# A change to a kernel

A Trainium2 kernel in raw Bass. Each change is traced through the code before it is run; then its result is given, and at the end why.

## The inputs

The reference program's inputs, by name, type and shape:

~~~text
L0_attn_x: float32 [4, 1024, 256]
L0_attn_W0: float32 [256, 256]
L0_attn_A_init: float32 [256, 8]
L0_attn_B_init: float32 [8, 256]
L0_attn_log_lr: float32 [256]
L0_attn_Wq: float32 [256, 256]
L0_attn_Wk: float32 [256, 256]
L0_attn_Wv: float32 [256, 256]
L0_attn_Wo: float32 [256, 256]
L0_attn_Wg: float32 [256, 256]
L0_attn_ln_g: float32 [256]
L0_attn_ln_b: float32 [256]
L0_attn_ls_g: float32 [256]
L0_ffn_gate_w: float32 [16, 256]
L0_ffn_Wg: float32 [16, 512, 256]
L0_ffn_Wu: float32 [16, 512, 256]
L0_ffn_Wd: float32 [16, 256, 512]
L0_ffn_Ws_g: float32 [512, 256]
L0_ffn_Ws_u: float32 [512, 256]
L0_ffn_Ws_d: float32 [256, 512]
L1_attn_gamma: float32 [256]
L1_attn_beta: float32 [256]
L1_attn_Wq: float32 [256, 1024]
L1_attn_Wkv: float32 [256, 2048]
L1_attn_Wo: float32 [1024, 256]
L1_ffn_Wr: float32 [8, 256]
L1_ffn_br: float32 [8]
L1_ffn_Wl1: float32 [8, 256, 1024]
L1_ffn_bl1: float32 [8, 1024]
L1_ffn_Wl2: float32 [8, 512, 256]
L1_ffn_bl2: float32 [8, 256]
L1_ffn_biases_N: float32 [8]
~~~

## The kernel

This version passes the check below. Parts that the changes do not touch are left out, as marked.

~~~python
from contextlib import ExitStack
import numpy as np
import concourse.bass as bass
from concourse import mybir
F32 = mybir.dt.float32
F32R = mybir.dt.float32r
I32 = mybir.dt.int32
U32 = mybir.dt.uint32
ALU = mybir.AluOpType
ACT = mybir.ActivationFunctionType
AX = mybir.AxisListType.X
ds = bass.ds
P = 128
B, T, C = 4, 1024, 256
N = B * T
NT = N // P
KC = C // P
CH = 512
NCH = N // CH
TC = CH // P
RANK = 8
EPS = 1e-5
ONE = 1
E0, F0 = 16, 512
CAP = 2 * T // E0
KF = F0 // P
HEADS, DH = 16, 64
INNER = HEADS * DH
PAIRS = HEADS // 2
TB = T // P
QKV = 3 * 2 * DH
SCALE = DH ** -0.5
E1, H1, TOP = 8, 512, 2
# ... lines 34 to 39 stand in the diff
        self.base, self.turn, self.k = 0, None, 0
    def loop(self, turn, per_turn):
        self.base, self.turn, self.per_turn, self.k = self.base + self.k, turn, per_turn, 0
    def end(self, turns):
        assert self.k == self.per_turn, (self.k, self.per_turn)
        self.base, self.turn, self.k = self.base + turns * self.per_turn, None, 0
    def done(self, ins):
        ins.then_inc(self.sem, 1)
        self.k += 1
    def wait(self):
        at = self.base + self.k
        self.eng.wait_ge(self.sem, (at if self.turn is None else self.turn * self.per_turn + at) + ONE)
class Scope:
# ... lines 53 to 55 left out
    def sb(self, name, cols, dt=F32, rows=P):
        return self.ctx.enter_context(self.nc.sbuf_tensor(f"{self.name}_{name}", [rows, cols], dt))
    def banks(self):
        ps = self.ctx.enter_context(self.nc.psum_tensor(f"{self.name}_ps", [P, 8 * CH], F32))
        self.all_banks = ps[:, :]
        return [ps[:, i * CH:(i + 1) * CH] for i in range(8)]
    def sem(self, name, software=False):
        assert not self.started
        self.from_one.append(not software)
        self.held.append(self.nc.alloc_semaphore(f"{self.name}_{name}"))
        return self.held[-1]
    def start(self):
        self.started = True
        engines = (self.nc.gpsimd, self.nc.vector, self.nc.scalar, self.nc.tensor, self.nc.sync)
        for i, sem in enumerate(x for x, one in zip(self.held, self.from_one) if one):
            engines[i % len(engines)].sem_inc(sem, ONE)
# ... lines 72 to 76 left out
    def sems(self, name, n=2, software=False):
        return [self.sem(f"{name}{i}", software) for i in range(n)]
# ... lines 79 to 82 left out
class Norm:
    def __init__(self, s, name):
        self.stats = s.sb(name + "_stats", NT * 6)
        self.mean, self.var, self.rstd, self.t, self.u, self.std = (s.sb(f"{name}_{x}", NT) for x in ("mean", "var", "rstd", "t", "u", "std"))
        self.var_ready, self.std_ready = s.sem(name + "_var_ready"), s.sem(name + "_std_ready")
# ... lines 88 to 115 left out
def normalize(nc, name, d, first):
    with ExitStack() as ctx:
# ... lines 118 to 121 left out
        ident = s.sb("ident", P)
# ... lines 123 to 126 left out
        xT = d.xnT if first else None
# ... lines 128 to 132 left out
        ps = s.banks()
        consts = s.sem("consts")
        x_in = s.sems("x_in", 8)
        dve_steps = s.sem("dve_steps")
        x_added = s.sem("x_added")
        loaded, squashed, gated = s.sems("loaded"), s.sems("squashed"), s.sems("gated")
        stage_ready = s.sems("stage_ready")
        turned_ps = s.sems("turned_ps")
        turned_sb = s.sems("turned_sb")
        stored = s.sems("stored")
        log_ps, log_sb = s.sems("log_ps"), s.sems("log_sb")
        x_stored = s.sem("x_stored")
        logs_stored = s.sem("logs_stored")
        H = NCH // 2
        s.start()
        with nc.Block() as block:
            @block.sync
            def _(sp):
                sp.dma_start(ident[:, :], d.ident).then_inc(consts, 16)
                sp.dma_start(gate_w[:, :], d.gate_w[name]).then_inc(consts, 16)
                sp.dma_start(gain[:, :], d.gain[name]).then_inc(consts, 16)
                sp.dma_start(off[:, :], d.off[name]).then_inc(consts, 16)
                for g in range(NCH):
                    sp.dma_start(tiles(x[:, g * TC * C:(g + 1) * TC * C]), rows_of(d.x, g)).then_inc(x_in[g], 16)
# ... lines 157 to 179 left out
                for u in range(2):
                    sp.wait_ge(stored[u], 16 * H * (1 if first else 1 + KC) + ONE)
# ... lines 182 to 184 left out
            def _(dve):
                st = Steps(dve, dve_steps)
                if first:
                    for g in range(NCH):
                        dve.wait_ge(x_in[g], 16 + ONE)
                        for t in range(g * TC, (g + 1) * TC):
                            st.done(dve.bn_stats(nx.stats[:, t * 6:t * 6 + 6], x[:, t * C:(t + 1) * C]))
                else:
                    for g in range(NCH):
                        dve.wait_ge(x_in[g], 16 + ONE)
                    with dve.Fori(0, H) as i:
                        st.loop(i, 2 * (2 + TC))
                        for u in range(2):
# ... lines 198 to 205 left out
                            for t in range(TC):
                                ins = dve.bn_stats(nx.stats[:, ds(i * (2 * TC * 6) + (u * TC + t) * 6, 6)],
# ... lines 208 to 213 left out
                with dve.Fori(0, H) as i:
                    st.loop(i, 2 * 2 * TC)
                    for u in range(2):
                        dve.wait_ge(turned_ps[u], KC * i + ONE)
                        dve.wait_ge(stored[u], 16 * i + ONE)
                        for t in range(TC):
                            at = i * (2 * TC) + (u * TC + t)
                            ins = dve.tensor_scalar(stage[u][:, t * C:(t + 1) * C], x[:, ds(at * C, C)],
# ... lines 222 to 225 left out
                        for t in range(TC):
                            at = i * (2 * TC) + (u * TC + t)
# ... lines 228 to 238 left out
                with dve.Fori(0, H) as i:
                    st.loop(i, 2 * TC)
                    for u in range(2):
                        dve.wait_ge(turned_ps[u], KC * H + KC * i + ONE)
                        dve.wait_ge(stored[u], 16 * H + ONE)
                        for t in range(TC):
                            at = i * (2 * TC) + (u * TC + t)
# ... lines 246 to 251 left out
            def _(pe):
                pe.wait_ge(consts, 64 + ONE)
                def turn(i, u, sweep):
                    pe.wait_ge(stage_ready[u], i + 1 + sweep * H + ONE)
                    for c in range(KC):
                        pe.wait_ge(turned_sb[u], KC * (i + sweep * H) + ONE)
                        for t in range(TC):
                            last = pe.transpose(ps[2 * u + c][:, t * P:(t + 1) * P],
                                                stage[u][:, t * C + c * P:t * C + (c + 1) * P], ident[:, :])
                        last.then_inc(turned_ps[u], 1)
                with pe.Fori(0, H) as i:
                    for u in range(2):
# ... lines 264 to 266 left out
                        for c in range(KC):
                            src = turned[u][:, c * CH:(c + 1) * CH]
# ... lines 269 to 275 left out
            def _(act):
# ... lines 277 to 283 left out
                with act.Fori(0, H) as i:
                    for u in range(2):
                        act.wait_ge(log_ps[u], i + ONE)
                        for c in range(KC):
                            act.wait_ge(turned_ps[u], KC * i + c + 1 + ONE)
                            act.activation(turned[u][:, c * CH:(c + 1) * CH], ps[2 * u + c], ACT.Copy).then_inc(turned_sb[u], 1)
# ... lines 290 to 292 left out
                        act.activation(logT[:, ds(i * (2 * CH) + u * CH, CH)], ps[4 + u][0:n_exp, :], ACT.Copy).then_inc(log_sb[u], 1)
                nh.root(act)
                act.wait_ge(consts, 64 + ONE)
                with act.Fori(0, H) as i:
                    for u in range(2):
                        if not first:
                            act.wait_ge(stored[u], 16 * H + 16 * KC * i + ONE)
                        for c in range(KC):
                            act.wait_ge(turned_ps[u], KC * H + KC * i + c + 1 + ONE)
                            dst = d.hT[:, ds(i * (2 * CH) + c * N + u * CH, CH)] if first else turned[u][:, c * CH:(c + 1) * CH]
                            act.activation(dst, ps[2 * u + c], ACT.Identity, scale=gain[:, c:c + 1], bias=off[:, c:c + 1]).then_inc(turned_sb[u], 1)
def bcast(ap, n):
    return ap.unsqueeze(2).to_broadcast([ap.shape[0], ap.shape[1], n])
def first_layer(nc, d):
    with ExitStack() as ctx:
# ... lines 308 to 316 left out
        ident = s.sb("ident", P)
# ... lines 318 to 327 left out
        hid = [s.sb(f"hid{f}", CH) for f in range(KF)]
        xr = [s.sb(f"xr{u}", TC * C) for u in range(2)]
        z_st = [s.sb(f"z{u}", TC * C) for u in range(2)]
        ps = s.banks()
        consts, router_in = s.sem("consts"), s.sem("router_in")
        prep, prep_ps = s.sem("prep"), s.sem("prep_ps")
        lr_exp = s.sem("lr_exp")
        rt_ps, rt_dve, rt_act, rows_ps, rows_sb = (s.sem(x) for x in ("rt_ps", "rt_dve", "rt_act", "rows_ps", "rows_sb"))
        picked, picks_ps = s.sem("picked"), s.sem("picks_ps")
        k_ps, v_ps, y_ps, q_ps, g_ps, o_ps, ffn_ps, dn_ps = (s.sem(x) for x in ("k_ps", "v_ps", "y_ps", "q_ps", "g_ps", "o_ps", "ffn_ps", "dn_ps"))
        k_done, y_done, th_done, gel_done, dn_done = (s.sem(x) for x in ("k_done", "y_done", "th_done", "gel_done", "dn_done"))
        v_read, q_read, o_done, hid_done, s_done = (s.sem(x) for x in ("v_read", "q_read", "o_done", "hid_done", "s_done"))
        dve_steps = s.sem("dve_steps")
        xr_in, s_made, s_out, z_out = s.sems("xr_in"), s.sems("s_made"), s.sems("s_out"), s.sems("z_out")
        z_made = s.sems("z_made")
# ... lines 343 to 345 left out
        with nc.Block() as block:
            @block.sync
            def _(sp):
                sp.dma_start(logT[:, :], d.logT["n0"]).then_inc(router_in, 16)
                sp.dma_start(ident[:, :], d.ident).then_inc(router_in, 16)
                for dst, src in ((a_t, d.w["A"]), (b_t, d.w["B"]), (w0, d.w["W0"]), (wo, d.w["Wo"]), (ls, d.w["ls"]),
                                 (lr_at, d.w["lr"]), (wk, d.w["Wk"]), (wv, d.w["Wv"]), (sg, d.w["Ws_g"]), (su, d.w["Ws_u"]),
                                 (sd, d.w["Ws_d"]), (wq, d.w["Wq"]), (wg, d.w["Wg"]), (pos, d.pos), (row0, d.row0)):
                    sp.dma_start(dst[:, :], src).then_inc(consts, 16)
# ... lines 355 to 367 left out
            def _(pe):
                pe.wait_ge(router_in, 32 + ONE)
                for t in range(NT):
                    b, j = t // TB, t % TB
                    at = (j * B + b) * E0
                    last = pe.transpose(ps[4][:, at:at + E0], logT[:, t * P:(t + 1) * P], ident[0:E0, 0:E0])
                last.then_inc(rt_ps, 1)
                pe.wait_ge(consts, 16 * N_CONST + ONE)
# ... lines 376 to 389 left out
                with pe.Fori(0, HB) as i:
                    for u in range(2):
# ... lines 392 to 396 left out
                        def up(f):
# ... lines 398 to 410 left out
                        pe.wait_ge(hid_done, 4 * g + ONE)
# ... lines 412 to 415 left out
                        pe.wait_ge(hid_done, 4 * g + 1 + ONE)
# ... lines 417 to 420 left out
                        for c in range(KC):
                            pe.wait_ge(y_done, 2 * g + c + 1 + ONE)
                            project(ps[c], wg, c, xn, g_ps)
                        pe.wait_ge(hid_done, 4 * g + 2 + ONE)
                        up(3)
                        pe.wait_ge(hid_done, 4 * g + 4 + ONE)
# ... lines 427 to 443 left out
                pe.transpose(ps[4][:, B * E0:2 * B * E0], picks_w[:, :], ident[0:B * E0, 0:B * E0]).then_inc(picks_ps, 1)
# ... lines 445 to 479 left out
            def _(dve):
# ... lines 481 to 494 left out
                for k in range(KC):
                    ins = dve.scalar_tensor_tensor(out=wo[:, k * C:(k + 1) * C], in0=wo[:, k * C:(k + 1) * C], scalar=0.5,
# ... lines 497 to 505 left out
                with dve.Fori(0, HB) as i:
                    st.loop(i, 2 * (2 * 3 + 4 * KC) + KC)
                    for u in range(2):
# ... lines 509 to 512 left out
                        def pick(r):
                            st.done(dve.max(best[:, :], work[:, :]))
                            st.wait()
                            at = i * 32 + (u * 2 + r) * 8
# ... lines 517 to 541 left out
                        for c in range(KC):
                            dve.wait_ge(q_ps, 2 * g + c + 1 + ONE)
                            ins = dve.scalar_tensor_tensor(out=t_sb[c][:, :], in0=ps[2 + c], scalar=lr_at[:, c:c + 1],
# ... lines 545 to 574 left out
def experts(nc, d):
    with ExitStack() as ctx:
        s = Scope(nc, "ex", ctx)
        wg, wu, wd = ([s.sb(f"{n}{u}", w) for u in range(2)] for n, w in (("wg", KC * F0), ("wu", KC * F0), ("wd", KF * C)))
        ident = s.sb("ident", P)
        rows = [s.sb(f"rows{u}", B, I32) for u in range(2)]
        xg = [s.sb(f"xg{u}", B * C) for u in range(2)]
        xT = [[s.sb(f"xT{u}{c}", B * CAP) for c in range(KC)] for u in range(2)]
        gel = [s.sb(f"gel{j}", B * CAP) for j in range(2)]
        hid = [s.sb(f"hid{f}", B * CAP) for f in range(KF)]
        eo = [s.sb(f"eo{u}", B * C) for u in range(2)]
        ps = s.banks()
        consts, picked, go, added = s.sem("consts"), s.sem("picked"), s.sem("go"), s.sem("added")
        w_in, gathered, scattered = s.sems("w_in"), s.sems("gathered", software=True), s.sems("scattered", software=True)
        t_ps, xt_done, ffn_ps, gel_done, hid_done, dn_ps, eo_done = (s.sem(x) for x in ("t_ps", "xt_done", "ffn_ps", "gel_done", "hid_done", "dn_ps", "eo_done"))
        HE = E0 // 2
        s.start()
        with nc.Block() as block:
            @block.sync
            def _(sp):
                sp.dma_start(ident[:, :], d.ident).then_inc(consts, 16)
                def load(e, u):
                    sp.dma_start(wg[u][:, :], d.w["eg"][ds(e * P, P), :]).then_inc(w_in[u], 16)
                    sp.dma_start(wu[u][:, :], d.w["eu"][ds(e * P, P), :]).then_inc(w_in[u], 16)
                    sp.dma_start(wd[u][:, :], d.w["ed"][ds(e * P, P), :]).then_inc(w_in[u], 16)
# ... lines 600 to 640 left out
            def _(pe):
                def turn(i, u):
                    e = i * 2 + u
                    pe.wait_ge(gathered[u], 16 * B * (i + 1))
                    pe.wait_ge(xt_done, KC * e + ONE)
                    for c in range(KC):
                        for b in range(B):
                            last = pe.transpose(ps[c][:, b * P:(b + 1) * P], xg[u][:, b * C + c * P:b * C + (c + 1) * P], ident[:, :])
                        last.then_inc(t_ps, 1)
# ... lines 650 to 676 left out
            def _(act):
                def turned(e, u):
                    for c in range(KC):
                        act.wait_ge(t_ps, KC * e + c + 1 + ONE)
                        act.activation(xT[u][c][:, :], ps[c], ACT.Copy).then_inc(xt_done, 1)
# ... lines 682 to 694 left out
            def _(dve):
                with dve.Fori(0, HE) as i:
                    for u in range(2):
                        e = i * 2 + u
                        for f in range(KF):
                            dve.wait_ge(gel_done, KF * e + f + 1 + ONE)
                            dve.tensor_tensor(out=hid[f][:, :], in0=gel[f % 2][:, :], in1=ps[3 + 2 * (f % 2)], op=ALU.mult).then_inc(hid_done, 1)
                        dve.wait_ge(added, e + ONE)
                        for b in range(B):
                            if b % 2 == 0:
                                dve.wait_ge(dn_ps, 2 * e + b // 2 + 1 + ONE)
                            dve.tensor_scalar(eo[u][:, b * C:(b + 1) * C], ps[6 + b // 2][:, (b % 2) * C:(b % 2 + 1) * C],
                                              d.slot_w[:, ds(b * E0 + e, 1)], None, ALU.mult).then_inc(eo_done, 1)
# ... lines 708 to 710 left out
QW = 2 * P
# ... lines 712 to 757 left out
def attention(nc, d):
    with ExitStack() as ctx:
# ... lines 760 to 764 left out
        ident = s.sb("ident", P)
# ... lines 766 to 777 left out
        ps = s.banks()
        ring = [ps[4], ps[5], ps[7]]
        def scores(n):
            at = n % 2 * 2 * CH
            return s.all_banks[:, at:at + (n // 2 + 1) * P]
        consts, bf_done = s.sem("consts"), s.sem("bf_done")
        h_in, y_out = s.sem("h_in"), s.sem("y_out")
        w_in = s.sems("w_in")
        qkv_read, rot_done, hi_done, lo_done = (s.sem(x) for x in ("qkv_read", "rot_done", "hi_done", "lo_done"))
        s_ps, max_done, exp_done, inv_done, norm_done = (s.sem(x) for x in ("s_ps", "max_done", "exp_done", "inv_done", "norm_done"))
        full, read = s.sems("full", RING), s.sems("read", RING)
        o_ps, o_done = s.sem("o_ps"), s.sem("o_done")
        y_staged, y_zero = s.sem("y_staged"), s.sem("y_zero")
        zeros_made, slots_zeroed = s.sem("zeros_made"), s.sem("slots_zeroed")
# ... lines 792 to 795 left out
        def run(eng, act_on, end=lambda b: None):
            act_on(FIRST_PLAN[0], -1, -1, 1)
            with eng.Fori(0, B - 1) as b:
                with eng.Fori(0, PAIRS // 2) as i:
                    for u in range(2):
                        act_on(BOTH[0], b * PAIRS + (i * 2 + u), i * 2 + u, u)
                end(b)
            it = (B - 1) * PAIRS
            with eng.Fori(0, PAIRS // 2 - 1) as i:
                for u in range(2):
                    act_on(BOTH[0], i * 2 + (it + u), i * 2 + u, u)
            act_on(BOTH[0], it + PAIRS - 2, PAIRS - 2, 0)
            act_on(LAST[0], it + PAIRS - 1, PAIRS - 1, 1)
            end(B - 1)
# ... lines 810 to 818 left out
        with nc.Block() as block:
            @block.sync
            def _(sp):
                for dst, src in ((ident, d.ident), (mask, d.mask), (wo, d.w["wo1"]), (cos, d.cos), (sin, d.sin)):
                    sp.dma_start(dst[:, :], src).then_inc(consts, 16)
                def open_sequence(b):
                    for c in range(KC):
                        sp.dma_start(h[:, c * T:(c + 1) * T], d.hT1[c * P:(c + 1) * P, ds(b * T, T)]).then_inc(h_in, 16)
                    sp.wait_ge(h_in, (b + 1) * (16 * KC) + ONE)
                    for u in range(2):
                        sp.dma_start(w[u][:, :], d.w["qkv"][u * P:(u + 1) * P, :]).then_inc(w_in[u], 16)
                def other_weights(b):
                    with sp.Fori(0, PAIRS // 2 - 1) as i:
                        for u in range(2):
                            sp.wait_ge(qkv_read, (b * PAIRS + (i * 2 + u + 1)) * TB + ONE)
                            sp.dma_start(w[u][:, :], d.w["qkv"][ds(i * (2 * P) + (2 + u) * P, P), :]).then_inc(w_in[u], 16)
                def store(b):
                    sp.wait_ge(y_staged, b + 1 + ONE)
                    sp.dma_start(d.y[ds(b * T, T), :].rearrange("(t p) c -> p t c", p=P), tiles(y_stage[:, :], TB)).then_inc(y_out, 16)
                open_sequence(0)
                sp.wait_ge(zeros_made, 1 + ONE)
                for j in range(ZERO_PARTS):
                    sp.dma_start(d.xd[j * TB * P:(j + 1) * TB * P, :].rearrange("(p r) c -> p (r c)", p=P), y_stage[:, :]).then_inc(slots_zeroed, 16)
# ... lines 842 to 849 left out
                sp.wait_ge(y_out, 16 * B + ONE)
            @block.tensor
            def _(pe):
                pe.wait_ge(consts, 16 * 5 + ONE)
# ... lines 854 to 856 left out
                def act_on(plan, it, pr, u):
                    r, nx = ring_uses(plan, it), it + 1
                    last_x = max([at for what, _, at in plan if what == "X"], default=0) + 1
                    for kind, n, use in plan:
                        if kind == "A":
                            if n == 0:
                                pe.wait_ge(w_in[1 - u], (it + u) * 8 + 16 + ONE)
# ... lines 864 to 869 left out
                        elif kind == "X":
# ... lines 871 to 874 left out
                            for t in range(4):
                                src = part(4 * half + t, m if m < 2 else 2 + (m - 2) // 2, int(m in (3, 5)))
# ... lines 877 to 925 left out
            def _(act):
                act.wait_ge(consts, 16 * 5 + ONE)
                act.activation(ident_b[:, :], ident[:, :], ACT.Copy).then_inc(bf_done, 1)
                act.activation(mask_b[:, :], mask[:, :], ACT.Copy).then_inc(bf_done, 1)
                def act_on(plan, it, pr, u):
                    r = ring_uses(plan, it)
                    def high(n):
                        act.wait_ge(rot_done, (it + 1) * TB + n + 1 + ONE)
                        x4 = rot[n % 2][:, :].rearrange("p (m c) -> p m c", m=4).unsqueeze(2).to_broadcast([P, 4, 2, DH])
                        act.activation(tile_parts(n)[:, :, 0:3:2, :].bitcast(F32R), x4, ACT.Copy).then_inc(hi_done, 1)
# ... lines 936 to 939 left out
                    for kind, n, use in plan:
# ... lines 941 to 947 left out
                        elif kind in "TU":
# ... lines 949 to 954 left out
                            dst = pT[quarter][n % 2][:, k0 * QW:k1 * QW].rearrange("p (k c) -> p k c", c=QW)[:, :, q * P:(q + 1) * P]
                            act.activation(dst, ring[bank][:, 0:(k1 - k0) * P].rearrange("p (k c) -> p k c", c=P), ACT.Copy).then_inc(read[bank], 1)
# ... lines 957 to 961 left out
                        elif kind == "X":
# ... lines 963 to 965 left out
                            dst = qT[1 - u][m] if m < 2 else kT[1 - u][(m - 2) // 2][m % 2]
                            act.activation(dst[:, half * CH:(half + 1) * CH], ring[bank], ACT.Copy).then_inc(read[bank], 1)
                        elif kind == "V":
                            act.wait_ge(o_ps, 4 * it + n + 1 + ONE)
                            act.activation(oT[:, n * QW:(n + 1) * QW], ps[6][:, 0:QW], ACT.Copy).then_inc(o_done, 1)
# ... lines 971 to 992 left out
            def _(dve):
                dve.wait_ge(consts, 16 * 5 + ONE)
                dve.memset(y_stage[:, :], 0.0).then_inc(zeros_made, 1)
                dve.memset(y[:, :], 0.0).then_inc(y_zero, 1)
                def end(b):
# ... lines 998 to 1003 left out
                    dve.wait_ge(y_out, b * 16 + ONE)
# ... lines 1005 to 1055 left out
def route(nc, d):
    with ExitStack() as ctx:
        s = Scope(nc, "rt", ctx)
        W = NT * E1
        ident, before, ones = s.sb("ident", P), s.sb("before", P), s.sb("ones", P)
        logT = s.sb("logT", N, rows=E1)
        br, bias, rank = s.sb("br", E1), s.sb("bias", E1), s.sb("rank", E1)
# ... lines 1063 to 1066 left out
        both, tot, run_ = s.sb("both", W), s.sb("tot", W), s.sb("run", W)
# ... lines 1068 to 1070 left out
        cnt, cnt_i, til, end, off = s.sb("cnt", E1), s.sb("cnt_i", E1, I32), s.sb("til", E1), s.sb("end", E1), s.sb("off", E1)
        eid = [s.sb(f"eid{j}", SLOT_TILES) for j in range(2)]
        slot_f = s.sb("slot_f", TOP * NT)
        ps = s.banks()
        consts, log_in, xn_in = s.sem("consts"), s.sem("log_in"), s.sem("xn_in")
        tok_ps, less_max, expd, masks, counted, steps, slots_done = (s.sem(x) for x in (
            "tok_ps", "less_max", "expd", "masks", "counted", "steps", "slots_done"))
        sent = s.sem("sent", software=True)
        def te(ap):
            return ap[:, :].rearrange("p (t e) -> p t e", e=E1)
        def et(ap):
            return ap[:, :].rearrange("p (e t) -> p e t", t=NT)
        def over_t(ap):
            return ap[:, :].unsqueeze(1).to_broadcast([P, NT, E1])
        s.start()
        with nc.Block() as block:
            @block.sync
            def _(sp):
                sp.dma_start(logT[:, :], d.logT["n1"]).then_inc(log_in, 16)
# ... lines 1090 to 1096 stand in the diff
                pool.wait_ge(xn_in, 16 + ONE)
                pool.wait_ge(slots_done, 1 + ONE)
                for k in range(TOP):
                    for t in range(NT):
                        pool.indirect_dma_start(out=d.xd, out_offset=bass.IndirectOffsetOnAxis(ap=d.tok_slot[:, k * NT + t:k * NT + t + 1], axis=0),
                                                in_=xn[:, t * C:(t + 1) * C], in_offset=None).then_inc(sent, 16)
                pool.wait_ge(sent, 16 * TOP * NT)
            @block.tensor
            def _(pe):
                pe.wait_ge(log_in, 16 + ONE)
                pe.wait_ge(consts, 16 * 6 + ONE)
                for t in range(NT):
                    last = pe.transpose(ps[0][:, t * E1:(t + 1) * E1], logT[:, t * P:(t + 1) * P], ident[0:E1, 0:E1])
# ... lines 1110 to 1118 left out
            def _(dve):
# ... lines 1120 to 1124 left out
                dve.wait_ge(consts, 16 * 6 + ONE)
# ... lines 1126 to 1129 left out
                dve.tensor_tensor(out=te(w), in0=te(sc), in1=bcast(top[:, :], E1), op=ALU.subtract).then_inc(less_max, 1)
# ... lines 1131 to 1159 left out
                do(dve.tensor_tensor_scan(out=end[:, :], data0=line[:, 0:E1], data1=til[:, :], initial=0.0, op0=ALU.mult, op1=ALU.add))
# ... lines 1161 to 1164 left out
                do(dve.tensor_tensor(out=te(slot), in0=ps[1][:, 0:W].rearrange("p (t e) -> p t e", e=E1),
                                     in1=run_[:, :].rearrange("p (e t) -> p t e", t=NT), op=ALU.add))
                do(dve.tensor_tensor(out=te(slot), in0=te(slot), in1=over_t(off), op=ALU.add))
                for k in range(TOP):
                    do(dve.tensor_tensor(out=tmp[:, :], in0=slot[:, :], in1=m[k][:, :], op=ALU.mult))
                    do(dve.tensor_reduce(out=slot_f[:, k * NT:(k + 1) * NT], in_=te(tmp), axis=AX, op=ALU.add))
                do(dve.tensor_copy(d.tok_slot[:, :], slot_f[:, :]))
                dve.wait_ge(steps, st.k + ONE)
                dve.nop().then_inc(slots_done, 1)
                do(dve.memset(eid[0][:, :], 0.0))
                for e in range(E1 - 1):
                    do(dve.scalar_tensor_tensor(out=eid[(e + 1) % 2][:, :], in0=tile_no[:, :], scalar=end[:, e:e + 1], in1=eid[e % 2][:, :],
                                                op0=ALU.is_ge, op1=ALU.add))
                do(dve.tensor_copy(d.tile_expert[:, :], eid[(E1 - 1) % 2][:, :]))
# ... lines 1179 to 1311 stand in the diff
        s = Scope(nc, "fin", ctx)
        y = [[s.sb(f"y{u}{k}", TC * C) for k in range(TOP)] for u in range(2)]
        x, a, th = ([s.sb(f"{n}{u}", TC * C) for u in range(2)] for n in ("x", "a", "th"))
        loaded, z_done, th_done, out_done, stored = (s.sems(x) for x in ("loaded", "z_done", "th_done", "out_done", "stored"))
        gathered = s.sems("gathered", software=True)
        steps = s.sem("steps")
        s.start()
        with nc.Block() as block:
            @block.gpsimd
            def _(pool):
                for g in range(NCH):
                    u = g % 2
                    pool.wait_ge(th_done[u], g // 2 + ONE)
                    pool.wait_ge(stored[u], 16 * (g // 2) + ONE)
                    for t in range(TC):
                        for k in range(TOP):
                            at = k * NT + g * TC + t
                            pool.indirect_dma_start(out=y[u][k][:, t * C:(t + 1) * C], out_offset=None, in_=d.yd,
                                                    in_offset=bass.IndirectOffsetOnAxis(ap=d.tok_slot[:, at:at + 1], axis=0)).then_inc(gathered[u], 16)
            @block.sync
            def _(sp):
                with sp.Fori(0, NCH // 2) as i:
# ... lines 1334 to 1349 left out
            def _(dve):
                st = Steps(dve, steps)
                with dve.Fori(0, NCH // 2) as i:
                    st.loop(i, 2 * (TC + 2))
                    for u in range(2):
                        dve.wait_ge(gathered[u], 16 * TC * TOP * (i + 1))
                        for t in range(TC):
                            cols = slice(t * C, (t + 1) * C)
                            st.done(dve.tensor_scalar(y[u][0][:, cols], y[u][0][:, cols], d.tok_w[:, ds(i * (2 * TC) + u * TC + t, 1)], None, ALU.mult))
                        st.wait()
                        for t in range(TC):
                            cols = slice(t * C, (t + 1) * C)
                            ins = dve.scalar_tensor_tensor(out=y[u][1][:, cols], in0=y[u][1][:, cols],
                                                           scalar=d.tok_w[:, ds(i * (2 * TC) + u * TC + t + NT, 1)],
                                                           in1=y[u][0][:, cols], op0=ALU.mult, op1=ALU.add)
                        ins.then_inc(z_done[u], 1)
# ... lines 1366 to 1376 left out
def build(nc, d):
# ... lines 1378 to 1380 left out
    d.logT = {"n0": scratch("logT_n0", [E0, N]), "n1": scratch("logT_n1", [E1, N])}
    d.s, d.z, d.x2, d.y = (scratch(n, [N, C]) for n in ("s_rows", "z_rows", "x2_rows", "y_rows"))
    d.hT1 = scratch("hT1_cols", [C, N])
    d.xd, d.yd = scratch("slot_in", [SLOTS, C]), scratch("slot_out", [SLOTS, C])
    with ExitStack() as kept:
        k = Scope(nc, "kept0", kept)
        d.slot_row, d.slot_w = k.sb("slot_row", E0 * B, I32), k.sb("slot_w", E0 * B)
        with ExitStack() as wide:
            w = Scope(nc, "wide", wide)
            d.xnT, d.hT = w.sb("xnT", KC * N), w.sb("hT", KC * N)
            normalize(nc, "n0", d, True)
            first_layer(nc, d)
        experts(nc, d)
    normalize(nc, "n1", d, False)
    attention(nc, d)
    with ExitStack() as kept:
        k = Scope(nc, "kept1", kept)
        d.tok_slot, d.tok_w = k.sb("tok_slot", TOP * NT, I32), k.sb("tok_w", TOP * NT)
# ... lines 1399 to 1406 stand in the diff
            moe(nc, d)
        combine(nc, d)
def kernel(**inputs):
    from concourse import bacc
    from concourse.bass_utils import run_bass_kernel_spmd
    def cols(a):
        rows, m = a.shape
        return a.reshape(rows // P, P, m).transpose(1, 0, 2).reshape(P, rows // P * m)
    def each(a):
        return np.concatenate([cols(m) for m in a], 1)
    def every(a):
        return np.broadcast_to(a.reshape(1, -1), (P, a.size))
    v = {n: np.asarray(a) for n, a in inputs.items()}
    a0, f0, a1, f1 = ({n[len(p):]: a for n, a in v.items() if n.startswith(p)} for p in ("L0_attn_", "L0_ffn_", "L1_attn_", "L1_ffn_"))
    w = {
        "A": a0["A_init"].T, "B": a0["B_init"], "W0": cols(a0["W0"]), "Wo": cols(a0["Wo"].T), "ls": every(a0["ls_g"]),
        "lr": cols(a0["log_lr"][:, None]), "Wk": cols(a0["Wk"].T), "Wv": cols(a0["Wv"].T), "Wq": cols(a0["Wq"].T), "Wg": cols(a0["Wg"].T),
        "Ws_g": cols(f0["Ws_g"].T), "Ws_u": cols(f0["Ws_u"].T), "Ws_d": cols(f0["Ws_d"].T),
# ... lines 1425 to 1431 stand in the diff
    w["qkv"] = np.concatenate([cols(np.concatenate([m[:, p * 2 * DH:(p + 1) * 2 * DH] for m in three], 1)) for p in range(PAIRS)])
    freq = (1.0 / 10000.0 ** (np.arange(0, DH, 2, dtype=np.float32) / DH)).astype(np.float32)
    angle = (np.arange(T, dtype=np.float32)[:, None] * freq[None]).astype(np.float64)
    def rotary(lo, hi, heads):
        head = np.concatenate([lo, hi], 1)
        return each([np.concatenate([head * SCALE] * heads + [head] * heads, 1)[t * P:(t + 1) * P] for t in range(TB)]).astype(np.float32)
    tables = {
        "ident": np.eye(P, dtype=np.float32),
        "pos": every((1.0 / (1.0 + 0.1 * np.log(np.arange(1, T + 1, dtype=np.float64)))).astype(np.float32)),
        "row0": (np.arange(B * E0) // E0 * T).astype(np.float32)[:, None],
        "cos": rotary(np.cos(angle), np.cos(angle), 1), "sin": rotary(-np.sin(angle), np.sin(angle), 2),
        "mask": np.triu(np.full((P, P), -3e38, np.float32), 1),
        "before": np.triu(np.ones((P, P), np.float32), 1),
        "rank": every(np.arange(E1, 0, -1, dtype=np.float32)),
        "tile_no": every(np.arange(SLOT_TILES, dtype=np.float32)),
# ... lines 1447 to 1449 left out
    def given(name, a):
        arrays["in_" + name] = a = np.ascontiguousarray(a)
# ... lines 1452 to 1459 left out
    d.ident, d.pos, d.row0, d.cos, d.sin, d.mask = t["ident"], t["pos"], t["row0"], t["cos"], t["sin"], t["mask"]
    d.before, d.rank, d.tile_no = t["before"], t["rank"], t["tile_no"]
# ... lines 1462 to 1465 left out
~~~

## The check

Each version is built for the chip and then run in the instruction-level simulator with its race detector on. The run must end, and the outputs must be finite and agree with the reference within bounds. A version can fail by a data race, a semaphore race, a deadlock, NaN or inf, wrong values, a read of memory that it has not written, or a refusal by the build. The simulator fills memory that was never written with NaN and refuses most reads of bytes that still belong to an earlier tile.

## Change 1, to the kernel above

~~~diff
--- before.py
+++ after.py
@@ -34,6 +34,7 @@
 KH = H1 // P
 SLOT_TILES = N * TOP // P + E1
 SLOTS = SLOT_TILES * P
+W1COLS = KC * 2 * H1 + 2 * KH
 class Steps:
     def __init__(self, eng, sem, per_turn=None):
         self.eng, self.sem, self.per_turn = eng, sem, per_turn
@@ -1090,7 +1091,7 @@
                 for dst, src in ((ident, d.ident), (before, d.before), (br, d.w["br"]), (bias, d.w["bias"]), (rank, d.rank), (tile_no, d.tile_no)):
                     sp.dma_start(dst[:, :], src).then_inc(consts, 16)
                 sp.dma_start(tiles(xn[:, :], NT), d.xn["n1"].rearrange("(t p) c -> p t c", p=P)).then_inc(xn_in, 16)
-                for dst, src in ((d.moe_ident, d.ident), (d.moe_w1, d.w["w1"]), (d.moe_w2, d.w["w2"]), (d.moe_b1, d.w["bl1"]), (d.moe_b2, d.w["bl2"])):
+                for dst, src in ((d.moe_ident, d.ident), (d.moe_w2, d.w["w2"]), (d.moe_b2, d.w["bl2"])):
                     sp.dma_start(dst[:, :], src).then_inc(d.moe_in, 16)
             @block.gpsimd
             def _(pool):
@@ -1179,133 +1180,127 @@
 def moe(nc, d):
     with ExitStack() as ctx:
         s = Scope(nc, "moe", ctx)
-        w1, w2, b1, b2, ident, consts = d.moe_w1, d.moe_w2, d.moe_b1, d.moe_b2, d.moe_ident, d.moe_in
-        xs = [s.sb(f"xs{u}", C) for u in range(2)]
+        w2, b2, ident, consts = d.moe_w2, d.moe_b2, d.moe_ident, d.moe_in
+        DEEP = 4
+        w1 = [s.sb(f"w1{q}", W1COLS) for q in range(DEEP)]
+        xs = [s.sb(f"xs{q}", C) for q in range(DEEP)]
         xT = [s.sb(f"xT{u}", C) for u in range(2)]
-        gate, up, hid = ([s.sb(f"{n}{u}", H1) for u in range(2)] for n in ("gate", "up", "hid"))
-        hT = s.sb("hT", H1)
+        gate, hid = ([s.sb(f"{n}{u}", H1) for u in range(2)] for n in ("gate", "hid"))
         yo = [s.sb(f"yo{u}", C) for u in range(2)]
         ps = s.banks()
-        x_in, y_out = s.sems("x_in"), s.sems("y_out")
-        xt_ps, xt_done, a_ps, b_ps, a_read, silu_done, b_read, hid_done, ht_ps, ht_done, y_ps, y_done = (s.sem(x) for x in (
-            "xt_ps", "xt_done", "a_ps", "b_ps", "a_read", "silu_done", "b_read", "hid_done", "ht_ps", "ht_done", "y_ps", "y_done"))
+        x_in, y_out = s.sems("x_in", DEEP), s.sems("y_out")
+        w_in = s.sems("w_in", DEEP)
+        xt_ps, xt_done, a_ps, b_ps, silu_done, hid_done, y_ps, y_done = (s.sem(x) for x in (
+            "xt_ps", "xt_done", "a_ps", "b_ps", "silu_done", "hid_done", "y_ps", "y_done"))
         L = SLOT_TILES
-        IN_LOOP = (L - 2) // 2
-        assert L % 2 == 0
+        ROUNDS = L // DEEP - 2
+        assert L % DEEP == 0
         def run(eng, step):
-            step(0, 0, True, False)
-            with eng.Fori(0, IN_LOOP) as i:
-                for u in range(2):
-                    step(i * 2 + 1 + u, 1 - u, False, False)
-            step(L - 1, 1, False, True)
+            for j in range(DEEP):
+                step(j, j, j // DEEP, j == 0, False)
+            with eng.Fori(1, ROUNDS + 1) as i:
+                for q in range(DEEP):
+                    step(i * DEEP + q, q, i, False, False)
+            for j in range(L - DEEP, L):
+                step(j, j % DEEP, j // DEEP, False, j == L - 1)
         def expert_of(eng, j):
-            return eng.value_load(d.tile_expert[0:1, ds(j, 1)], min_val=0, max_val=E1 - 1)
+            at = d.tile_expert[0:1, j:j + 1] if isinstance(j, int) else d.tile_expert[0:1, ds(j, 1)]
+            return eng.value_load(at, min_val=0, max_val=E1 - 1)
         s.start()
         with nc.Block() as block:
             @block.sync
             def _(sp):
-                def load(j, u):
-                    sp.dma_start(xs[u][:, :], d.xd[ds(j * P, P), :]).then_inc(x_in[u], 16)
-                def store(j, u):
+                def load(j, q):
+                    e = expert_of(sp, j)
+                    sp.dma_start(xs[q][:, :], d.xd[ds(j * P, P), :] if not isinstance(j, int) else d.xd[j * P:(j + 1) * P, :]).then_inc(x_in[q], 16)
+                    sp.dma_start(w1[q][:, :], d.w["w1"][ds(e * P, P), :]).then_inc(w_in[q], 16)
+                def step(j, q, i, first, last):
+                    if not (isinstance(j, int) and j >= L - DEEP):
+                        sp.wait_ge(b_ps, j + 1 + ONE)
+                        load(j + DEEP, q)
                     sp.wait_ge(y_done, j + 1 + ONE)
-                    sp.dma_start(d.yd[ds(j * P, P), :], yo[u][:, :]).then_inc(y_out[u], 16)
-                load(0, 0)
-                load(1, 1)
-                with sp.Fori(0, IN_LOOP) as i:
-                    for u in range(2):
-                        sp.wait_ge(xt_ps, i * 2 + u + 1 + ONE)
-                        load(i * 2 + u + 2, u)
-                        store(i * 2 + u, u)
-                store(L - 2, 0)
-                store(L - 1, 1)
+                    sp.dma_start(d.yd[ds(j * P, P), :] if not isinstance(j, int) else d.yd[j * P:(j + 1) * P, :], yo[q % 2][:, :]).then_inc(y_out[q % 2], 16)
+                for q in range(DEEP):
+                    load(q, q)
+                run(sp, step)
                 for u in range(2):
                     sp.wait_ge(y_out[u], 16 * (L // 2) + ONE)
             @block.tensor
             def _(pe):
-                pe.wait_ge(consts, 16 * 5 + ONE)
-                def turn(j, u, n):
-                    pe.wait_ge(x_in[u], n + ONE)
+                pe.wait_ge(consts, 16 * 3 + ONE)
+                def turn(j, q, i):
+                    pe.wait_ge(x_in[q], 16 * i + 16 + ONE)
                     pe.wait_ge(xt_done, j + ONE)
                     for c in range(KC):
-                        last = pe.transpose(ps[5][:, c * P:(c + 1) * P], xs[u][:, c * P:(c + 1) * P], ident[:, :])
+                        last = pe.transpose(ps[5][:, c * P:(c + 1) * P], xs[q][:, c * P:(c + 1) * P], ident[:, :])
                     last.then_inc(xt_ps, 1)
-                def step(j, u, first, last_one):
-                    e = expert_of(pe, j)
-                    e_before = None if first else expert_of(pe, j - 1)
+                def step(j, q, i, first, last_one):
+                    u = q % 2
                     def half(o, bank, signal):
-                        for k in range(KC):
-                            last = pe.matmul(bank, xT[u][:, k * P:(k + 1) * P], w1[:, ds(e * (KC * 2 * H1) + (k * 2 + o) * H1, H1)],
-                                             start=k == 0, stop=k == KC - 1)
+                        for m in range(KH):
+                            for k in range(KC):
+                                at = k * 2 * H1 + o * H1 + m * P
+                                last = pe.matmul(bank[:, m * P:(m + 1) * P], w1[q][:, at:at + P], xT[u][:, k * P:(k + 1) * P],
+                                                 start=k == 0, stop=k == KC - 1)
                         last.then_inc(signal, 1)
-                    def turn_hidden(j, u):
+                    def down(j, u):
+                        e = expert_of(pe, j)
                         pe.wait_ge(hid_done, j + 1 + ONE)
-                        pe.wait_ge(ht_done, j + ONE)
-                        for k in range(KH):
-                            last = pe.transpose(ps[4][:, k * P:(k + 1) * P], hid[u][:, k * P:(k + 1) * P], ident[:, :])
-                        last.then_inc(ht_ps, 1)
-                    def down(j, f):
-                        pe.wait_ge(ht_done, j + 1 + ONE)
                         pe.wait_ge(y_done, j + ONE)
                         for k in range(KH):
-                            last = pe.matmul(ps[6][:, 0:C], hT[:, k * P:(k + 1) * P], w2[:, ds(f * (KH * C) + k * C, C)], start=k == 0, stop=k == KH - 1)
+                            last = pe.matmul(ps[6][:, 0:C], hid[u][:, k * P:(k + 1) * P], w2[:, ds(e * (KH * C) + k * C, C)], start=k == 0, stop=k == KH - 1)
                         last.then_inc(y_ps, 1)
                     pe.wait_ge(xt_done, j + 1 + ONE)
+                    pe.wait_ge(w_in[q], 16 * i + 16 + ONE)
                     if not first:
-                        pe.wait_ge(a_read, j - 1 + ONE)
-                        pe.wait_ge(b_read, j - 1 + ONE)
+                        pe.wait_ge(hid_done, j - 1 + ONE)
                     half(0, ps[2 * u], a_ps)
-                    if not first:
-                        turn_hidden(j - 1, 1 - u)
                     half(1, ps[2 * u + 1], b_ps)
                     if not last_one:
-                        turn(j + 1, 1 - u, (j + 1 - (1 - u)) * 8 + 16)
+                        turn(j + 1, (q + 1) % DEEP, i + (q + 1) // DEEP)
                     if not first:
-                        down(j - 1, e_before)
+                        down(j - 1, 1 - u)
                     if last_one:
-                        turn_hidden(j, u)
-                        down(j, e)
-                turn(0, 0, 16)
+                        down(j, u)
+                turn(0, 0, 0)
                 run(pe, step)
             @block.scalar
             def _(act):
                 def x_turned(j, u):
                     act.wait_ge(xt_ps, j + 1 + ONE)
                     act.activation(xT[u][:, :], ps[5][:, 0:C], ACT.Copy).then_inc(xt_done, 1)
-                def h_turned(j):
-                    act.wait_ge(ht_ps, j + 1 + ONE)
-                    act.activation(hT[:, :], ps[4], ACT.Copy).then_inc(ht_done, 1)
-                def step(j, u, first, last):
-                    if not first:
-                        h_turned(j - 1)
-                    act.wait_ge(a_read, j + 1 + ONE)
-                    act.activation(gate[u][:, :], gate[u][:, :], ACT.Silu).then_inc(silu_done, 1)
+                def step(j, q, i, first, last):
+                    u = q % 2
+                    act.wait_ge(a_ps, j + 1 + ONE)
+                    for m in range(KH):
+                        ins = act.activation(gate[u][:, m * P:(m + 1) * P], ps[2 * u][:, m * P:(m + 1) * P], ACT.Silu,
+                                             bias=w1[q][:, W1COLS - 2 * KH + m:W1COLS - 2 * KH + m + 1])
+                    ins.then_inc(silu_done, 1)
                     if not last:
                         x_turned(j + 1, 1 - u)
-                    else:
-                        h_turned(j)
                 x_turned(0, 0)
                 run(act, step)
             @block.vector
             def _(dve):
-                dve.wait_ge(consts, 16 * 5 + ONE)
+                dve.wait_ge(consts, 16 * 3 + ONE)
                 def out(j, u, n):
                     e = expert_of(dve, j)
                     dve.wait_ge(y_out[u], n + ONE)
                     dve.wait_ge(y_ps, j + 1 + ONE)
                     dve.tensor_tensor(out=yo[u][:, :], in0=ps[6][:, 0:C], in1=b2[:, ds(e * C, C)], op=ALU.add).then_inc(y_done, 1)
-                def step(j, u, first, last):
-                    e = expert_of(dve, j)
-                    dve.wait_ge(a_ps, j + 1 + ONE)
-                    dve.tensor_tensor(out=gate[u][:, :], in0=ps[2 * u], in1=b1[:, ds(e * (2 * H1), H1)], op=ALU.add).then_inc(a_read, 1)
+                def step(j, q, i, first, last):
+                    u = q % 2
                     dve.wait_ge(b_ps, j + 1 + ONE)
-                    dve.tensor_tensor(out=up[u][:, :], in0=ps[2 * u + 1], in1=b1[:, ds(e * (2 * H1) + H1, H1)], op=ALU.add).then_inc(b_read, 1)
-                    dve.wait_ge(b_read, j + 1 + ONE)
                     dve.wait_ge(silu_done, j + 1 + ONE)
-                    dve.tensor_tensor(out=hid[u][:, :], in0=gate[u][:, :], in1=up[u][:, :], op=ALU.mult).then_inc(hid_done, 1)
+                    for m in range(KH):
+                        ins = dve.scalar_tensor_tensor(out=hid[u][:, m * P:(m + 1) * P], in0=ps[2 * u + 1][:, m * P:(m + 1) * P],
+                                                       scalar=w1[q][:, W1COLS - KH + m:W1COLS - KH + m + 1],
+                                                       in1=gate[u][:, m * P:(m + 1) * P], op0=ALU.add, op1=ALU.mult)
+                    ins.then_inc(hid_done, 1)
                     if not first:
-                        out(j - 1, 1 - u, (j - 2 + u) * 8)
+                        out(j - 1, 1 - u, 16 * (i * 2 + q // 2 - (1 - u)) if q else 16 * (i * 2 - 1))
                     if last:
-                        out(j, u, (j - u) * 8)
+                        out(j, u, 16 * (i * 2 + q // 2))
                 run(dve, step)
 def combine(nc, d):
     with ExitStack() as ctx:
@@ -1399,8 +1394,8 @@
         d.tile_expert = k.sb("tile_expert", SLOT_TILES, I32)
         with ExitStack() as weights:
             k = Scope(nc, "moe_in", weights)
-            d.moe_w1, d.moe_w2 = k.sb("w1", E1 * KC * 2 * H1), k.sb("w2", E1 * KH * C)
-            d.moe_b1, d.moe_b2, d.moe_ident = k.sb("b1", E1 * 2 * H1), k.sb("b2", E1 * C), k.sb("ident", P)
+            d.moe_w2 = k.sb("w2", E1 * KH * C)
+            d.moe_b2, d.moe_ident = k.sb("b2", E1 * C), k.sb("ident", P)
             d.moe_in = k.sem("loaded")
             k.start()
             route(nc, d)
@@ -1425,7 +1420,8 @@
         "eg": np.concatenate([cols(m.T) for m in f0["Wg"]]), "eu": np.concatenate([cols(m.T) for m in f0["Wu"]]),
         "ed": np.concatenate([cols(m.T) for m in f0["Wd"]]),
         "wo1": cols(a1["Wo"]),
-        "w1": each(f1["Wl1"]), "w2": each(f1["Wl2"]), "bl1": every(f1["bl1"]), "bl2": every(f1["bl2"]),
+        "w1": np.concatenate([np.concatenate([cols(m), cols(n[:, None])], 1) for m, n in zip(f1["Wl1"], f1["bl1"])]),
+        "w2": each(f1["Wl2"]), "bl2": every(f1["bl2"]),
         "br": every(f1["br"]), "bias": every(f1["biases_N"]),
     }
     three = (a1["Wq"], a1["Wkv"][:, :INNER], a1["Wkv"][:, INNER:])
~~~

### Trace

1. Hunks in order.
 - `W1COLS` is added: KC·2·H1 + 2·KH = 2·2·512 + 8 = 2056.
 - `route`'s SP queue drops the loads of w1 and b1; `d.moe_in` now collects three loads (48).
 - `moe` gets four rotating buffers `w1[q]` and `xs[q]` (DEEP = 4), with semaphores `x_in[q]` and `w_in[q]`. `up`, `hT`, `ht_*`, `a_read` and `b_read` go away. The hidden product comes out already turned, so bank 4 falls idle.
 - The loop becomes 4 peeled steps, a `Fori(1, ROUNDS + 1)` of four steps, and 4 peeled steps.
 - SP, PE, ACT and DVE steps are rewritten.
 - `build` shrinks the kept weights; the host packs each expert's w1 with its b1 columns.

2. Loop shape. SLOT_TILES = 4096·2/128 + 8 = 72, and ROUNDS = 72/4 − 2 = 16. Peeled j = 0..3 carry i = 0; the loop i = 1..16 gives j = 4..67; peeled j = 68..71 carry i = 17. All 72 tiles are covered once.

3. Host layout. `cols(m)` turns [256, 1024] into [128, 2048] with column k·1024 + o·512 + m·128, matching `at = k * 2 * H1 + o * H1 + m * P`. `cols(n[:, None])` gives 8 columns at 2048..2055. Gate reads 2048 + m and up reads `W1COLS - KH + m` = 2052 + m, which are hidden blocks m and 4 + m. The rows stack as e·128, so `ds(e * P, P)` picks expert e.

4. Matmul orientation. The Trainium skill's tensor page gives `lhsT.T @ rhs`. Stationary w1 [channel, hidden] and moving xT [channel, token] give [hidden, token]; four m blocks fill one 512-column bank. Does the `start` for m = 1 spoil m = 0? The k loop is inside, so m = 0 is finished by then, and `first_mm` clears bits, not data. `down` takes hid [hidden, token] with w2 [hidden, C] and yields [token, C], as the store expects.

5. Operands. The ACT bias is a [128, 1] SBUF column. DVE's `scalar_tensor_tensor` has one PSUM tensor, one SBUF tensor and an SBUF scalar, all starting at partition 0. The four w1 buffers take 4·2056·4 = 32896 bytes per partition against 65536 before, so space drops.

6. Is the x and weight arrival count right? j = 0 waits 16·0 + 16 on `w_in[0]`; j = 4 waits 32; j = 71 waits 16·17 + 16 = 288 on `w_in[3]`. Each buffer gets 18 loads, 288 in all. `turn(j + 1, (q + 1) % DEEP, i + (q + 1) // DEEP)` at j = 3 asks for buffer 0 with i = 1, that is 32, which is tile 4's load. The counts agree.

7. Can it deadlock? SP at j = 0 waits for b_ps 1, loads tile 4, then waits for y_done 1. PE reaches `down(0)` inside step 1, after half 1 and `turn(2)`; tiles 1 and 2 are already loaded. At j = 3, `turn(4)` needs tile 4, loaded in SP's step 0. At j = 67 SP loads tile 71; from 68 on it loads none, and step 71 does its own `down(71, u)`. No cycle appears.

8. The output buffer wait. Tile j−1 needs (j−1)//2 earlier stores of its parity. q = 1: 2i. q = 2: 2i + 1 − 1 = 2i. q = 3: 2i + 1. q = 0: 2i − 1. The final `out(71)` gets 16·(34 + 1) = 560, the 35 earlier stores. This agrees with the formulas.

9. Reuse of banks, gate and hid. PE at j waits `hid_done, j - 1 + ONE`, so DVE has finished tile j−2, whose last steps read ps[2u+1] and gate[u]; `silu_done` before that covers ACT's read of ps[2u]. ACT's next write of gate[u] follows a_ps, after that same wait. DVE's write of hid[u] at j waits for b_ps j+1, which PE reaches after `down(j-2)` at the end of its step j−1; the skill says matmuls complete in program order.

10. Reuse of xs[q]. The last reader is `turn(j)`; ACT's copy answers it through `xt_done`, and PE waits for that before b_ps j. So `load(j + DEEP, q)` writes xs[q] after its read.

11. Reuse of w1[q]: does b_ps cover every reader? SP runs `sp.wait_ge(b_ps, j + 1 + ONE)` and then `sp.dma_start(w1[q][:, :], ...)`, which writes all 2056 columns. PE's reads are done at b_ps. But the bias columns have two other readers. ACT reads `bias=w1[q][:, W1COLS - 2 * KH + m:...]` after a_ps. DVE reads `scalar=w1[q][:, W1COLS - KH + m:...]` only after it has waited for the very same b_ps value and for silu_done.

12. Numbers for j = 0. b_ps reaches 1 (plus ONE). SP is released and issues tile 4's load into w1[0]; DVE is released by the same increment and reads w1[0] columns 2052..2055. Could another SP wait order them? SP's next wait, `y_done, j + 1 + ONE`, comes after the load. At j = 0 it has no previous wait in this block. `hid_done` and `silu_done` never appear on SP, and the register load of the expert orders nothing with DVE. Only 68..71 issue no load. If the load lands first, tile 0 takes tile 4's expert's bias wherever the experts differ.

13. Remaining places. The consts wait 16·3 matches three loads. Before, b1 stayed resident, so no consumer had to guard it; packing the bias into the rotating buffer created the missing dependency. The register load on SP is new in this block; its builder is not printed and no fault is assumed.

14. Weighing. Counts, layout and progress hold; the one fault is the w1[q] refill against ACT's and DVE's bias reads. It is unordered at tile 0 on every schedule, so a race detector should report it before any value comparison; wrong values would only be the downstream effect. The forecast is a data race.

Verdict before the run: it fails with a data race (chance of passing: 4 in 100).

### Result

The version failed with a data race.

~~~text
RaceCondition: Single-core race (core 0)
WRITE(moe_w10) without proper synchronization with prior op READ(moe_w10) which is Activation instruction #2357, but this WRITE is only synchronized with Activation instructions through #2356. The current op is SDMA packets on HWDGE queue of SP (qSPDynamicHW) engines 0,1,2,3,4,5,6,7,8,9,10,11,12,13,14,15 (#243 on engine 0).
Prior Instruction I-10510 : ACT Activation wait:S[moe_a_ps]>=2 out=[dt.float32@moe_gate0_set:[[512, 128], [1, 128]]] in=[dt.float32@moe_ps_set:[[4096, 128], [1, 128]], dt.float32@moe_w10_set+2048:[[2056, 128], [1, 1]], 1, 0] func=ActivationFunctionType.Silu 
Current Instruction I-9472 :  SP DMACopy out=[dt.float32@moe_w10_set:[[2056, 128], [1, 2056]], R64[SP_bcreg0_lo:SP_bcreg0_hi]] in=[dt.float32@in_w_w1_set:R[SP_tmp_9470][[2056, 128], [1, 2056]], R64[SP_bcreg0_lo:SP_bcreg0_hi]] queue=qSPDynamicHW mode=Copy oob_is_err=True cce_op=AluOpType.bypass single_packet=False ant_dge_precooked=True  update:S[moe_w_in0]+=16
~~~

## Why change 1 failed

Another version passed the same check. Against the failing version:

~~~diff
--- before.py
+++ after.py
@@ -1216,7 +1216,7 @@
                     sp.dma_start(w1[q][:, :], d.w["w1"][ds(e * P, P), :]).then_inc(w_in[q], 16)
                 def step(j, q, i, first, last):
                     if not (isinstance(j, int) and j >= L - DEEP):
-                        sp.wait_ge(b_ps, j + 1 + ONE)
+                        sp.wait_ge(hid_done, j + 1 + ONE)
                         load(j + DEEP, q)
                     sp.wait_ge(y_done, j + 1 + ONE)
                     sp.dma_start(d.yd[ds(j * P, P), :] if not isinstance(j, int) else d.yd[j * P:(j + 1) * P, :], yo[q % 2][:, :]).then_inc(y_out[q % 2], 16)
@@ -1298,7 +1298,7 @@
                                                        in1=gate[u][:, m * P:(m + 1) * P], op0=ALU.add, op1=ALU.mult)
                     ins.then_inc(hid_done, 1)
                     if not first:
-                        out(j - 1, 1 - u, 16 * (i * 2 + q // 2 - (1 - u)) if q else 16 * (i * 2 - 1))
+                        out(j - 1, 1 - u, 16 * (i * 2 + (q - 1) // 2))
                     if last:
                         out(j, u, 16 * (i * 2 + q // 2))
                 run(dve, step)
~~~

The rule comes from the code: a refill of `w1[q]` must follow every read of the old tile's bytes. SP runs `sp.wait_ge(b_ps, j + 1 + ONE)` and then `load(j + DEEP, q)`, which writes all 2056 columns, the bias columns included. `b_ps` covers PE's matmul reads, and through PE's `xt_done` wait it covers ACT only as far as `x_turned(0, 0)`, likely the message's #2356.

The next ACT instruction, #2357, waits `S[moe_a_ps]>=2` (0 + 1 + ONE, so tile 0) and reads `moe_w10_set+2048`, the gate bias for m = 0. Nothing on SP waits for it, so the DMA I-9472 into `moe_w10`, likely tile 4's load, is unordered with I-10510. DVE's `scalar=w1[q][...]` read is open in the same way.

The repair's `sp.wait_ge(hid_done, j + 1 + ONE)` cures it. DVE increments `hid_done` on its last bias-reading instruction, and it waits first for `silu_done`, which ACT raises on its last bias read. The new `out` count gives the same values as the old one, so it bears on nothing here.

A chip is exposed too: the Trainium skill's overview calls unsynchronised concurrent access to the same memory a real hazard. Whether the load lands early enough to swap a bias depends on timing (not run).

The trace in hindsight. Steps 11 and 12 decided it: `b_ps` releases SP while ACT's `bias=` and DVE's `scalar=` reads of `w1[q]` may still be pending. Step 12 worked the numbers through the DVE pair; the message names the ACT pair, which step 11 had already listed. Recounted and holding: 72 tiles, ROUNDS 16, j = 4..67 in the loop, 2056 columns, 32896 bytes, 288 on each arrival semaphore, 560 for the last output. Step 8's counts also agree with the repair's rewritten expression for every q: 2i − 1, 2i, 2i, 2i + 1. The pass of the other version settles, for the simulator, the doubts on layout, operands and progress that steps 3 to 7 closed.

To carry over. When a per-expert constant moves from a resident buffer into a rotating one, list every engine that reads any column of that buffer and check that the refill's wait follows the last of them, not only the matmuls.
